# Phase-one pipeline of a fused transformer layer: separate q/k staging buffers and store semaphores, moved waits, redistributed mask conversion, and early activation-table loads

A Trainium2 kernel in raw Bass, reviewed for correctness before it was run.

## The reference

~~~python
import numpy as np
import jax
import jax.numpy as jnp
def _softmax(x, axis=-1):
    return jax.nn.softmax(x, axis=axis)
def _gelu(x):
    return jax.nn.gelu(x, approximate=True)
def _silu(x):
    return jax.nn.silu(x)
def _sigmoid(x):
    return jax.nn.sigmoid(x)
def _layernorm(x, axis=-1, eps=1e-05):
    m = jnp.mean(x, axis=axis, keepdims=True)
    v = jnp.var(x, axis=axis, keepdims=True)
    return (x - m) / jnp.sqrt(v + eps)
def _scatter_add(tgt, idx, src, axis=0):
    return tgt.at[idx].add(src)
def _segment_sum(src, seg, n):
    return jax.ops.segment_sum(src, seg, n)
kernel_name = 'mk_cond_seq_d1_seqx_r4_e2ad25'
def setup_inputs(seed: int=0):
    np.random.seed(seed)
    _w = jnp.asarray
    def _rec_inputs():
        import jax
        import jax.numpy as jnp
        _rk = jax.random.key(seed)
        x = -0.0005207 + 1.001 * jax.random.normal(jax.random.fold_in(_rk, 1), (2, 1024, 256), jnp.float32)
        _lenS = 1024 - jax.random.randint(jax.random.fold_in(_rk, 7), (2,), 0, max(1, 1024 // 4) + 1, jnp.int32)
        _lenS2 = 1024 - jax.random.randint(jax.random.fold_in(_rk, 8), (2,), 0, max(1, 1024 // 4) + 1, jnp.int32)
        itok_B_34_63 = jax.random.randint(jax.random.fold_in(_rk, 12), (2,), 34, 64, jnp.int32)
        fside_Bx16xSxS_0 = -1.47943e-05 + 1.00017 * jax.random.normal(jax.random.fold_in(_rk, 13), (2, 16, 1024, 1024), jnp.float32)
        _validS = jnp.arange(1024)[None, :] < _lenS[:, None]
        _validS2 = jnp.arange(1024)[None, :] < _lenS2[:, None]
        _causal = jnp.tril(jnp.ones((1024, 1024), dtype=bool))
        mask_Bx1xSxS_bk0 = jnp.logical_not(jnp.broadcast_to(_validS[:, None, None, :], (2, 1, 1024, 1024)))
        return (x, itok_B_34_63, fside_Bx16xSxS_0, mask_Bx1xSxS_bk0)
    x, itok_B_34_63, fside_Bx16xSxS_0, mask_Bx1xSxS_bk0 = _rec_inputs()
    def _L0_cond_setup():
        import jax, jax.numpy as jnp
        import numpy as np
        import math
        D_MODEL = 256
        N_HEAD = 16
        HEAD_DIM = D_MODEL // N_HEAD
        D_FF = 1024
        NUM_STEPS = 100.0
        RESCALE = 4000.0
        EPS = 1e-05
        def _sin_emb(t):
            half = D_MODEL // 2
            x = t.astype(jnp.float32) / NUM_STEPS * RESCALE
            freqs = jnp.exp(jnp.arange(half, dtype=jnp.float32) * (-math.log(10000.0) / (half - 1)))
            e = x[:, None] * freqs[None, :]
            return jnp.concatenate([jnp.sin(e), jnp.cos(e)], axis=-1)
        def _ln(x):
            m = jnp.mean(x, axis=-1, keepdims=True)
            v = jnp.var(x, axis=-1, keepdims=True)
            return (x - m) / jnp.sqrt(v + EPS)
        def _gelu2(x):
            return x * jax.nn.sigmoid(1.702 * x)
        key = jax.random.key(seed)
        ks = jax.random.split(key, 24)
        B, S, D, F = (4, 128, D_MODEL, D_FF)
        std = 0.02
        inp = {'src': jax.random.normal(ks[0], (B, S, D), dtype=jnp.float32), 'src_mask': jax.random.randint(ks[1], (B, 1, S, S), 0, 2).astype(bool), 'timestep': jax.random.randint(ks[2], (B,), 0, 100, dtype=jnp.int32), 'attention_bias': jax.random.normal(ks[3], (B, N_HEAD, S, S), dtype=jnp.float32), 'W_ada': jax.random.normal(ks[4], (D, 2 * D), dtype=jnp.float32) * std, 'b_ada': jnp.zeros((2 * D,), dtype=jnp.float32), 'Wq': jax.random.normal(ks[5], (D, D), dtype=jnp.float32) * std, 'bq': jnp.zeros((D,), dtype=jnp.float32), 'Wk': jax.random.normal(ks[6], (D, D), dtype=jnp.float32) * std, 'bk': jnp.zeros((D,), dtype=jnp.float32), 'Wv': jax.random.normal(ks[7], (D, D), dtype=jnp.float32) * std, 'bv': jnp.zeros((D,), dtype=jnp.float32), 'Wo': jax.random.normal(ks[8], (D, D), dtype=jnp.float32) * std, 'bo': jnp.zeros((D,), dtype=jnp.float32), 'W1': jax.random.normal(ks[9], (D, F), dtype=jnp.float32) * std, 'b1': jnp.zeros((F,), dtype=jnp.float32), 'W2': jax.random.normal(ks[10], (F, D), dtype=jnp.float32) * std, 'b2': jnp.zeros((D,), dtype=jnp.float32), 'g2': jnp.ones((D,), dtype=jnp.float32), 'beta2': jnp.zeros((D,), dtype=jnp.float32)}
        return inp
    _L0_cond_all = _L0_cond_setup()
    _L0_cond_in = {k: v for k, v in _L0_cond_all.items() if k in ('W_ada', 'b_ada', 'Wq', 'bq', 'Wk', 'bk', 'Wv', 'bv', 'Wo', 'bo', 'W1', 'b1', 'W2', 'b2', 'g2', 'beta2')}
    del _L0_cond_all
    return {'x': x, 'itok_B_34_63': itok_B_34_63, 'fside_Bx16xSxS_0': fside_Bx16xSxS_0, 'mask_Bx1xSxS_bk0': mask_Bx1xSxS_bk0, 'L0_cond_W_ada': _L0_cond_in['W_ada'], 'L0_cond_b_ada': _L0_cond_in['b_ada'], 'L0_cond_Wq': _L0_cond_in['Wq'], 'L0_cond_bq': _L0_cond_in['bq'], 'L0_cond_Wk': _L0_cond_in['Wk'], 'L0_cond_bk': _L0_cond_in['bk'], 'L0_cond_Wv': _L0_cond_in['Wv'], 'L0_cond_bv': _L0_cond_in['bv'], 'L0_cond_Wo': _L0_cond_in['Wo'], 'L0_cond_bo': _L0_cond_in['bo'], 'L0_cond_W1': _L0_cond_in['W1'], 'L0_cond_b1': _L0_cond_in['b1'], 'L0_cond_W2': _L0_cond_in['W2'], 'L0_cond_b2': _L0_cond_in['b2'], 'L0_cond_g2': _L0_cond_in['g2'], 'L0_cond_beta2': _L0_cond_in['beta2']}
def reference(x, itok_B_34_63, fside_Bx16xSxS_0, mask_Bx1xSxS_bk0, L0_cond_W_ada, L0_cond_b_ada, L0_cond_Wq, L0_cond_bq, L0_cond_Wk, L0_cond_bk, L0_cond_Wv, L0_cond_bv, L0_cond_Wo, L0_cond_bo, L0_cond_W1, L0_cond_b1, L0_cond_W2, L0_cond_b2, L0_cond_g2, L0_cond_beta2):
    import jax
    import jax.numpy as jnp
    def _L0_cond_ref(src, src_mask, timestep, attention_bias, W_ada, b_ada, Wq, bq, Wk, bk, Wv, bv, Wo, bo, W1, b1, W2, b2, g2, beta2):
        import jax, jax.numpy as jnp
        import numpy as np
        import math
        D_MODEL = 256
        N_HEAD = 16
        HEAD_DIM = D_MODEL // N_HEAD
        D_FF = 1024
        NUM_STEPS = 100.0
        RESCALE = 4000.0
        EPS = 1e-05
        def _sin_emb(t):
            half = D_MODEL // 2
            x = t.astype(jnp.float32) / NUM_STEPS * RESCALE
            freqs = jnp.exp(jnp.arange(half, dtype=jnp.float32) * (-math.log(10000.0) / (half - 1)))
            e = x[:, None] * freqs[None, :]
            return jnp.concatenate([jnp.sin(e), jnp.cos(e)], axis=-1)
        def _ln(x):
            m = jnp.mean(x, axis=-1, keepdims=True)
            v = jnp.var(x, axis=-1, keepdims=True)
            return (x - m) / jnp.sqrt(v + EPS)
        def _gelu2(x):
            return x * jax.nn.sigmoid(1.702 * x)
        B, S, D = src.shape
        emb = jax.nn.silu(_sin_emb(timestep)) @ W_ada + b_ada
        scale, shift = jnp.split(emb[:, None, :], 2, axis=-1)
        x = _ln(src) * (1.0 + scale) + shift
        q = (x @ Wq + bq).reshape(B, S, N_HEAD, HEAD_DIM).transpose(0, 2, 1, 3)
        k = (x @ Wk + bk).reshape(B, S, N_HEAD, HEAD_DIM).transpose(0, 2, 1, 3)
        v = (x @ Wv + bv).reshape(B, S, N_HEAD, HEAD_DIM).transpose(0, 2, 1, 3)
        scores = jnp.einsum('bhqd,bhkd->bhqk', q / math.sqrt(HEAD_DIM), k)
        scores = scores + attention_bias
        scores = jnp.where(src_mask, -jnp.inf, scores.astype(jnp.float32))
        probs = jax.nn.softmax(scores, axis=-1).astype(v.dtype)
        ctx = jnp.einsum('bhqk,bhkd->bhqd', probs, v)
        ctx = ctx.transpose(0, 2, 1, 3).reshape(B, S, D)
        x = x + (ctx @ Wo + bo)
        h = _ln(x) * g2 + beta2
        ff = _gelu2(h @ W1 + b1) @ W2 + b2
        return x + ff
    x = _L0_cond_ref(x, mask_Bx1xSxS_bk0, itok_B_34_63, fside_Bx16xSxS_0, L0_cond_W_ada, L0_cond_b_ada, L0_cond_Wq, L0_cond_bq, L0_cond_Wk, L0_cond_bk, L0_cond_Wv, L0_cond_bv, L0_cond_Wo, L0_cond_bo, L0_cond_W1, L0_cond_b1, L0_cond_W2, L0_cond_b2, L0_cond_g2, L0_cond_beta2)
    return x
_drawn_inputs = setup_inputs
def setup_inputs(seed=0):
    import zlib
    import numpy as np
    out = dict(_drawn_inputs(seed))
    spreads = {'L0_cond_b_ada': (0.0, 0.1),
     'L0_cond_bq': (0.0, 0.8),
     'L0_cond_bk': (0.0, 0.8),
     'L0_cond_bv': (0.0, 0.273),
     'L0_cond_bo': (0.0, 0.1),
     'L0_cond_b1': (0.0, 0.1),
     'L0_cond_b2': (0.0, 0.1),
     'L0_cond_g2': (1.0, 0.6),
     'L0_cond_beta2': (0.0, 0.79)}
    factors = {'fside_Bx16xSxS_0': 8.0, 'L0_cond_Wq': 8.0, 'L0_cond_Wk': 8.0, 'L0_cond_Wv': 3.413}
    for name, (base, spread) in spreads.items():
        noise = np.random.default_rng([zlib.crc32(name.encode()), seed]).standard_normal(out[name].shape)
        drawn = base * np.exp(spread * noise) if base else spread * noise
        out[name] = jnp.asarray(drawn.astype(out[name].dtype))
    for name, factor in factors.items():
        out[name] = (out[name] * factor).astype(out[name].dtype)
    return out
~~~

## The kernel before

This version passed the check below.

Parts that the change does not touch are left out, as marked.

~~~python
import math
from contextlib import ExitStack
import numpy as np
import concourse.bass as bass
from concourse import mybir
P = 128
B, S, D, H, F = 2, 1024, 256, 16, 1024
HD = D // H
U = B * H
T = S // P
DC = D // P
FC = F // P
GT = 4
GN = GT * P
NG = S // GN
QK = 2 * DC
VW = 32
QUADS = 4
QW = S // QUADS
PARTS = 4
PER_GROUP = 16 * (2 + 3)
STAGED = 4
EPS = 1e-5
MASKED = -3.0e38
NO_KEY = 1.5e38
PE_TILES = (2,)
DVE_MASKS = []
POOL_MASKS = [(t, half) for t in range(T) if t not in PE_TILES for half in range(2)
              if (t, half) not in [m[1:] for m in DVE_MASKS]]
ACT_TILES = ()
MAGIC = 1.5 * 2.0**23
TWO_PI_1 = 6.28125
TWO_PI_2 = round((2 * math.pi - TWO_PI_1) * 2**20) / 2**20
TWO_PI_3 = 2 * math.pi - TWO_PI_1 - TWO_PI_2
PI_BELOW = 3.1415925
F32 = mybir.dt.float32
F32R = mybir.dt.float32r
BF16 = mybir.dt.bfloat16
U8 = mybir.dt.uint8
I32 = mybir.dt.int32
ALU = mybir.AluOpType
ACT = mybir.ActivationFunctionType
def layer_kernel(nc, a, out):
    q_parts = nc.dram_tensor("q_parts", (U, 2, HD, S), F32, kind="Internal").ap()
    k_parts = nc.dram_tensor("k_parts", (U, 3, HD, S), F32, kind="Internal").ap()
    x1_dram = nc.dram_tensor("x1_dram", (B, S, D), F32, kind="Internal").ap()
    ctx = ExitStack()
    with ctx:
        def sb(name, shape, dt=F32):
            return ctx.enter_context(nc.sbuf_tensor(name, shape, dt))
        def sem(name):
            return ctx.enter_context(nc.semaphore(name))
# ... lines 53 to 57 left out
        def as_row(name, n):
            return a[name].rearrange("(o n) -> o n", o=1).broadcast_to([P, n])
        def as_columns(name):
            return a[name].rearrange("(c p) -> p c", p=P)
        def as_chunks(name):
            return a[name].rearrange("(c p) n -> p c n", p=P)
        early = ctx.enter_context(ExitStack())
        def early_sb(name, shape, dt=F32):
            return early.enter_context(nc.sbuf_tensor(name, shape, dt))
        ident = sb("ident", [P, P])
        ident_bf = sb("ident_bf", [P, P], BF16)
        v_all = sb("v_all", [P, U, T, HD])
# ... lines 70 to 80 left out
        w_2 = early_sb("w_2", [P, FC, D])
        neg_mask = early_sb("neg_mask", [P, B, T, S], BF16)
        ring = early_sb("ring", [P, T, S])
        big = early_sb("big", [P, 2, T, S])
        banks = ctx.enter_context(nc.psum_tensor("banks", [P, 8, 512], F32))
        big_words = big[:, :, :, :].rearrange("p a t s -> p (a t s)")
        taken = [0]
        def carve(*shape, dt=F32):
            n = int(np.prod(shape)) // (4 if dt == U8 else 1)
            flat = big_words[:, taken[0]:taken[0] + n]
            taken[0] += n
            assert taken[0] <= 2 * T * S
            if dt != F32:
                flat = flat.bitcast(dt)
            if len(shape) == 1:
                return flat
            names = "abc"[:len(shape)]
            sizes = dict(zip(names[1:], shape[1:]))
            return flat.rearrange(f"p ({' '.join(names)}) -> p {' '.join(names)}", **sizes)
        def over(row, n):
            return row.rearrange("p (o k) -> p o k", o=1).broadcast_to([P, n, row.shape[-1]])
        x1 = ctx_all
        xT = [carve(DC, GN) for _ in range(NG)]
        qk_f32 = [carve(GN) for _ in range(2)]
        qk_parts = [carve(2, GN, dt=F32R) for _ in range(2)]
        mask_u8 = [carve(T, S, dt=U8) for _ in range(B)]
        w_q, w_k, w_v = (carve(DC, D) for _ in range(3))
        w_ada = carve(DC, 2 * D)
        b_v = carve(D)
        b_ada = carve(2 * D)
        mod = carve(B, 2 * D)
        silu_wide = carve(DC * B, P)
        small = carve(32)
        freqs, b_q, b_k, b_qs = small[:, 0:1], small[:, 1:3], small[:, 3:5], small[:, 5:7]
        t_f, t_q, t_hi, t_lo = small[:, 8:10], small[:, 10:12], small[:, 12:14], small[:, 14:16]
        angle, turns, silu, e_neg = small[:, 16:20], small[:, 20:24], small[:, 24:28], small[:, 28:32]
        stats = carve(B, T, 6)
        mean_var = carve(B, T, 2)
        rstd = carve(B, T)
        consts_in, w_in, ffn_w_in = sem("consts_in"), sem("w_in"), sem("ffn_w_in")
        x_in_ready = [sem(f"x_in_ready{b}") for b in range(B)]
        x1_saved = sem("x1_saved")
        early_in, w_ada_in = sem("early_in"), sem("w_ada_in")
        mask_in, mask_done = [sem(f"mask_in{b}") for b in range(B)], sem("mask_done")
        angle_ready, sin_ready, en_ready = sem("angle_ready"), sem("sin_ready"), sem("en_ready")
        silu_ready, ada_ready = sem("silu_ready"), sem("ada_ready")
        var_ready, std_ready, x1_ready = sem("var_ready"), sem("std_ready"), sem("x1_ready")
        xT_ready, xT_saved = sem("xT_ready"), sem("xT_saved")
        qk_ready, qk_copied, qk_split = sem("qk_ready"), sem("qk_copied"), sem("qk_split")
        parts_saved = [sem(f"parts_saved{i}") for i in range(2)]
        v_ready, v_saved, b_qs_ready = sem("v_ready"), sem("v_saved"), sem("b_qs_ready")
        dve_step, pool_step, fixed_ready = sem("dve_step"), sem("pool_step"), sem("fixed_ready")
        bias_in = [sem(f"bias_in{t}") for t in range(T)]
        stacks_in = [sem(f"stacks_in{i}") for i in range(2)]
        def load_bias(sp, u, t):
            sp.dma_start(ring[:, t, :], a["bias"][u, t * P:(t + 1) * P, :]).then_inc(bias_in[t], 16)
        def load_stacks(sp, u, parity):
            for r in range(2):
                rows = slice(2 * HD * r, 2 * HD * (r + 1))
                for src, dst in ((q_parts[u, :, :, :], q_st), (k_parts[u, r:r + 2, :, :], k_st)):
                    sp.dma_start(dst[rows, parity, :].bitcast(F32), src.rearrange("a d s -> (a d) s"))\
                      .then_inc(stacks_in[parity], 16)
        early_loads = [(t_i[:, :], as_row("itok", B)), (freqs, a["freqs"].rearrange("(p o) -> p o", o=1))]
        const_loads = [
            (ident[:, :], a["ident"]), (b_ada, as_row("b_ada", 2 * D)), (b_q, as_columns("bq")),
            (b_k, as_columns("bk")), (b_v, as_row("bv", D)),
        ]
        b_1, b_1s = cols[:, 0:FC], cols[:, FC:2 * FC]
        g_2, beta_2 = cols[:, 2 * FC:2 * FC + DC], cols[:, 2 * FC + DC:]
        ffn_loads = [
            (w_o[:, :, :], as_chunks("Wo")), (w_1[:, :, :], as_chunks("W1")), (w_2[:, :, :], as_chunks("W2")),
            (b_1, as_columns("b1")),
            (g_2, as_columns("g2")), (beta_2, as_columns("beta2")),
        ]
        block = ctx.enter_context(nc.Block())
        @block.sync
        def _(sp):
# ... lines 158 to 165 left out
            for b in range(B):
                sp.dma_start(mask_u8[b], a["mask"][b, :, :].rearrange("(t p) k -> p t k", p=P))\
                  .then_inc(mask_in[b], 16)
            def store_x1(k):
                b, g = divmod(k, NG)
                sp.wait_ge(x1_ready, k + 1)
                sp.dma_start(x1_dram[b, g * GN:(g + 1) * GN, :].rearrange("(c p) d -> p c d", p=P),
                             x1[:, b, g * GT:(g + 1) * GT, :]).then_inc(x1_saved, 16)
            store_x1(0)
            for k in range(B * NG):
                b, g = divmod(k, NG)
                if k + 1 < B * NG:
                    store_x1(k + 1)
                if k == NG:
                    for i in range(2):
                        sp.wait_ge(parts_saved[i], 32 + PER_GROUP * NG)
                    sp.wait_ge(fixed_ready, 1)
                    load_stacks(sp, 0, 0)
                    load_stacks(sp, 1, 1)
                for n in range(QK):
                    sp.wait_ge(qk_split, 2 + QK * k + n + 1)
                    dst = (q_parts, k_parts)[n // DC]
                    first_head = b * H + (n % DC) * (H // DC)
                    for part in range((2, 3)[n // DC]):
                        sp.dma_start(dst[first_head:first_head + H // DC, part, :, g * GN:(g + 1) * GN],
                                     qk_parts[n % 2][:, part % 2, :].bitcast(F32))\
                          .then_inc(parts_saved[n % 2], 16)
            for i in range(2):
                sp.wait_ge(parts_saved[i], 32 + PER_GROUP * NG * B)
        @block.gpsimd
        def _(pool):
            for w, name in ((w_q, "Wq"), (w_k, "Wk"), (w_v, "Wv")):
                pool.dma_start(w, as_chunks(name)).then_inc(w_in, 16)
            pool.memset(q_st[:, :, :].bitcast(F32), 0.0)
            pool.memset(k_st[:, :, :].bitcast(F32), 0.0)
            pool.memset(v_st[:, :, :, :], 0.0).then_inc(pool_step, 1)
            pool.wait_ge(pool_step, 1)
            pool.memset(v_st[:, :, :, HD:HD + 1], 1.0).then_inc(fixed_ready, 1)
            pool.wait_ge(consts_in, 16 * len(const_loads))
            pool.tensor_copy(ident_bf[:, :], ident[:, :]).then_inc(fixed_ready, 1)
            for dst, src in ffn_loads:
                pool.dma_start(dst, src, allow_slow_non_contiguous=True).then_inc(ffn_w_in, 16)
        @block.scalar
        def _(act):
            act.wait_ge(angle_ready, 1)
            act.activation(silu, angle, ACT.Sin).then_inc(sin_ready, 1)
            act.wait_ge(sin_ready, 1)
            act.activation(e_neg, silu, ACT.Exp, scale=-1.0).then_inc(en_ready, 1)
            act.wait_ge(var_ready, 1)
            act.activation(rstd, mean_var[:, :, :, 1], ACT.Sqrt).then_inc(std_ready, 1)
            for t in range(T):
                load_bias(act, 0, t)
            def copy_xT(k):
                act.wait_ge(xT_ready, k + 1)
                for c in range(DC):
                    act.activation(xT[k % 2][:, c, :], banks[:, c, :], ACT.Copy).then_inc(xT_saved, 1)
            copy_xT(0)
            act.wait_ge(b_qs_ready, 1)
            for k in range(B * NG):
                b, g = divmod(k, NG)
                for n in range(QK):
                    act.wait_ge(qk_ready, QK * k + n + 1)
                    act.wait_ge(qk_split, QK * k + n + 1)
                    act.activation(qk_f32[n % 2], banks[:, 2 + n % 2, :], ACT.Identity,
                                   bias=(b_qs, b_k)[n // DC][:, n % DC:n % DC + 1],
                                   scale=(HD ** -0.5, 1.0)[n // DC]).then_inc(qk_copied, 1)
                if k + 1 < B * NG:
                    copy_xT(k + 1)
                act.wait_ge(mask_in[b], 16)
                for t in range(GT * g, GT * (g + 1)):
                    act.activation(neg_mask[:, b, t, :], mask_u8[b][:, t, :], ACT.Copy, scale=MASKED)\
                       .then_inc(mask_done, 1)
        @block.vector
        def _(dve):
            steps = [0]
            def step(instruction):
                instruction.then_inc(dve_step, 1)
                steps[0] += 1
                dve.wait_ge(dve_step, steps[0])
            dve.sem_inc(qk_split, 2)
            dve.sem_inc(v_saved, 2)
            for i in range(2):
                dve.sem_inc(parts_saved[i], 32)
            dve.wait_ge(early_in, 16 * len(early_loads))
            step(nc.vector.tensor_copy(t_f, t_i[:, :]))
            step(nc.vector.tensor_scalar(t_q, t_f, 0.01, None, ALU.mult))
            step(nc.vector.tensor_copy(t_bf[:, :], t_q))
            step(nc.vector.tensor_tensor(t_lo, t_q, t_bf[:, :], ALU.subtract))
            step(nc.vector.scalar_tensor_tensor(t_hi, t_bf[:, :], -100.0, t_f, ALU.mult, ALU.add))
            step(nc.vector.scalar_tensor_tensor(t_hi, t_lo, -100.0, t_hi, ALU.mult, ALU.add))
            step(nc.vector.scalar_tensor_tensor(t_q, t_hi, 0.01, t_q, ALU.mult, ALU.add))
            for c in range(DC):
                step(nc.vector.tensor_scalar(angle[:, c * B:(c + 1) * B], t_q, 4000.0, freqs,
                                             ALU.mult, ALU.mult))
            step(nc.vector.tensor_scalar(turns, angle, 1 / (2 * math.pi), None, ALU.mult))
            step(nc.vector.tensor_scalar(turns[:, B:], turns[:, B:], 0.25, None, ALU.add))
            step(nc.vector.tensor_scalar(turns, turns, MAGIC, None, ALU.add))
            step(nc.vector.tensor_scalar(turns, turns, -MAGIC, None, ALU.add))
            for part in (TWO_PI_1, TWO_PI_2, TWO_PI_3):
                step(nc.vector.scalar_tensor_tensor(angle, turns, -part, angle, ALU.mult, ALU.add))
            step(nc.vector.tensor_scalar(angle[:, B:], angle[:, B:], math.pi / 2, None, ALU.add))
            nc.vector.tensor_scalar(angle, angle, PI_BELOW, -PI_BELOW, ALU.min, ALU.max)\
              .then_inc(angle_ready, 1)
            def moments(b):
                dve.wait_ge(x_in_ready[b], 16)
                for t in range(T):
                    last = nc.vector.bn_stats(stats[:, b, t, :], x1[:, b, t, :])
                return last
            moments(0)
            dve.wait_ge(en_ready, 1)
            step(nc.vector.tensor_scalar(e_neg, e_neg, 1.0, None, ALU.add))
            step(nc.vector.reciprocal(e_neg, e_neg))
            step(nc.vector.tensor_tensor(silu, silu, e_neg, ALU.mult))
            nc.vector.tensor_copy(silu_wide, silu.rearrange("p (c o) -> p c o", o=1)
                                  .broadcast_to([P, DC * B, P])).then_inc(silu_ready, 1)
            dve.wait_ge(consts_in, 16 * len(const_loads))
            nc.vector.tensor_scalar(b_qs, b_q, HD ** -0.5, None, ALU.mult).then_inc(b_qs_ready, 1)
            step(moments(1))
            for b in range(B):
                for t in range(T):
                    last = nc.vector.bn_aggr(mean_var[:, b, t, :], stats[:, b, t, :])
            step(last)
            nc.vector.tensor_scalar(mean_var[:, :, :, 1], mean_var[:, :, :, 1], EPS, None, ALU.add)\
              .then_inc(var_ready, 1)
            for i in range(B):
                dve.wait_ge(ada_ready, i + 1)
                last = nc.vector.tensor_tensor(mod[:, i, :], banks[:, 6 + i, :], b_ada, ALU.add)
            step(last)
            step(nc.vector.tensor_scalar(mod[:, :, 0:D], mod[:, :, 0:D], 1.0, None, ALU.add))
            dve.wait_ge(std_ready, 1)
            step(nc.vector.reciprocal(rstd, rstd))
            def modulate(k):
                b, g = divmod(k, NG)
                tiles = range(g * GT, (g + 1) * GT)
                for t in tiles:
                    last = nc.vector.scalar_tensor_tensor(
                        x1[:, b, t, :], x1[:, b, t, :], mean_var[:, b, t, 0:1], mod[:, b, 0:D],
                        ALU.subtract, ALU.mult)
                step(last)
                for t in tiles:
                    last = nc.vector.scalar_tensor_tensor(
                        x1[:, b, t, :], x1[:, b, t, :], rstd[:, b, t:t + 1], mod[:, b, D:2 * D],
                        ALU.mult, ALU.add)
                last.then_inc(x1_ready, 1)
            modulate(0)
            for k in range(B * NG):
                b, g = divmod(k, NG)
                if k + 1 < B * NG:
                    modulate(k + 1)
                for n in range(QK):
                    dve.wait_ge(qk_copied, 2 + QK * k + n + 1)
                    dve.wait_ge(parts_saved[n % 2], 32 + PER_GROUP * k + 32 * (n // DC))
                    hi, lo = (qk_parts[n % 2][:, i, :] for i in range(2))
                    step(nc.vector.tensor_copy(hi, qk_f32[n % 2]))
                    nc.vector.tensor_tensor(lo, qk_f32[n % 2], hi.bitcast(F32), ALU.subtract)\
                      .then_inc(qk_split, 1)
                for i in range(2):
                    dve.wait_ge(v_ready, 2 * k + i + 1)
                    kt = g * GT + 2 * i
                    nc.vector.tensor_tensor(
                        v_all[:, b * H:(b + 1) * H, kt:kt + 2, :].rearrange("p h t d -> p t h d"),
                        banks[:, 4 + i, :].rearrange("p (t h d) -> p t h d", t=2, h=H),
                        over(b_v, 2).rearrange("p t (h d) -> p t h d", h=H),
                        ALU.add).then_inc(v_saved, 1)
        @block.tensor
        def _(pe):
            pe.sem_inc(xT_saved, DC)
            pe.sem_inc(qk_copied, 2)
            pe.wait_ge(silu_ready, 1)
            pe.wait_ge(w_ada_in, 16)
            for i in range(B):
                for c in range(DC):
                    last = nc.tensor.matmul(banks[:, 6 + i, :], silu_wide[:, c * B + i, :], w_ada[:, c, :],
                                            start=(c == 0), stop=(c == DC - 1))
                last.then_inc(ada_ready, 1)
            pe.wait_ge(consts_in, 16 * len(const_loads))
            pe.wait_ge(w_in, 16 * 3)
            def transpose_x1(k):
                b, g = divmod(k, NG)
                pe.wait_ge(x1_ready, k + 1)
                pe.wait_ge(xT_saved, DC * k + DC)
                for c in range(DC):
                    for i in range(GT):
                        last = nc.tensor.transpose(banks[:, c, i * P:(i + 1) * P],
                                                   x1[:, b, g * GT + i, c * P:(c + 1) * P], ident[:, :])
                last.then_inc(xT_ready, 1)
            transpose_x1(0)
            for k in range(B * NG):
                pe.wait_ge(xT_saved, DC * k + 2 * DC)
                for n in range(QK):
                    w, c = (w_q, w_k)[n // DC], n % DC
                    pe.wait_ge(qk_copied, QK * k + n + 1)
                    for kc in range(DC):
                        last = nc.tensor.matmul(banks[:, 2 + n % 2, :], w[:, kc, c * P:(c + 1) * P],
                                                xT[k % 2][:, kc, :], start=(kc == 0), stop=(kc == DC - 1))
                    last.then_inc(qk_ready, 1)
                if k + 1 < B * NG:
                    transpose_x1(k + 1)
                for i in range(2):
                    pe.wait_ge(v_saved, 2 * k + i + 1)
                    for j in range(2):
                        t = 2 * i + j
                        for kc in range(DC):
                            last = nc.tensor.matmul(banks[:, 4 + i, j * D:(j + 1) * D],
                                                    xT[k % 2][:, kc, t * P:(t + 1) * P], w_v[:, kc, :],
                                                    start=(kc == 0), stop=(kc == DC - 1))
                    last.then_inc(v_ready, 1)
        masked = sem("masked")
# ... lines 374 to 385 left out
        LEAD = 2
        HALF = T // 2
        def save_raw(act, u):
            act.wait_ge(pv_done, u + 3)
            act.wait_ge(back_ready, u + 1)
            act.activation(raw_ctx[:, :], banks[:, 6, 0:QW], ACT.Copy).then_inc(raw_saved, 1)
        def back(pe, u):
            pe.wait_ge(raw_saved, u + 2)
            pe.wait_ge(ctx_stored, u + 1)
            for i in range(QW // P):
                last = nc.tensor.transpose(banks[:, 7, i * P:(i + 1) * P],
                                           raw_ctx[:, i * P:(i + 1) * P], ident[:, :])
            last.then_inc(back_ready, 1)
        def normalise(dve, u):
# ... lines 400 to 429 left out
        def _(pool):
            def head(u, parity):
                for t in range(T):
# ... lines 433 to 437 left out
                    pool.tensor_tensor(
                        ring[:, t, keys], ring[:, t, keys],
                        neg_mask[:, bass.ds(u // H, 1), t, keys].rearrange("p o k -> p (o k)"),
                        ALU.add).then_inc(masked, len(halves))
            pool.wait_ge(mask_done, T)
            head_pairs(pool, 0, H, head)
            pool.wait_ge(mask_done, T * B)
            head_pairs(pool, H, U, head)
        @block.vector
        def _(dve):
# ... lines 448 to 461 left out
            def head(u, parity, normalises=True, ahead=True):
                for t in range(T):
# ... lines 464 to 476 left out
                    for step, tile, half in DVE_MASKS:
                        if step == t:
                            keys = slice(half * S // 2, (half + 1) * S // 2)
                            dve.wait_ge(bias_in[tile], 16 * u + 16)
                            nc.vector.tensor_tensor(
                                ring[:, tile, keys], ring[:, tile, keys],
                                neg_mask[:, bass.ds(u // H, 1), tile, keys].rearrange("p o k -> p (o k)"),
                                ALU.add).then_inc(dve_masked, 1)
            dve.wait_ge(x1_saved, 16 * NG * B)
            dve.sem_inc(ctx_stored, 1)
# ... lines 487 to 496 left out
        def _(act):
# ... lines 498 to 501 left out
            def head(u, parity, saves=True, ahead=True):
                for t in range(T):
# ... lines 504 to 511 left out
                    if t == 4:
                        act.activation(
                            v_st[:, parity, :, 0:HD],
                            v_all[:, bass.ds(u, 1), :, :].rearrange("p o t d -> p (o t) d"),
                            ACT.Copy).then_inc(v_staged, 1)
                    for half in range(2 if t in ACT_TILES else 1):
                        act.wait_ge(pt_ready[half], T * half + T * u + t + 1)
                        act.activation(pts[parity][:, half * HALF:(half + 1) * HALF, t * P:(t + 1) * P],
                                       banks[:, 4 + half, :].rearrange("p (k q) -> p k q", k=HALF),
                                       ACT.Copy).then_inc(pt_saved[half], 1)
            act.sem_inc(raw_saved, 1)
            for i in range(2):
# ... lines 524 to 532 left out
        def _(pe):
            def scores(u, parity, t):
# ... lines 535 to 538 left out
                for c in range(S // 512):
# ... lines 540 to 543 left out
                    if by_pe:
                        mask = neg_mask[:, bass.ds(u // H, 1), t, c * 512:(c + 1) * 512]
                        last = nc.tensor.matmul(banks[:, s + c, :], ident_bf[:, :],
                                                mask.rearrange("p o k -> p (o k)"), start=False, stop=True)
                last.then_inc(scores_ready, 1)
            def transposes(u, t):
                pe.wait_ge(probs_ready, T * u + t + 1)
                for half in range(2):
                    pe.wait_ge(pt_saved[half], T * u + t + 1)
                    for k in range(HALF):
                        kt = half * HALF + k
                        last = nc.tensor.transpose(banks[:, 4 + half, k * P:(k + 1) * P],
                                                   ring[:, t, kt * P:(kt + 1) * P], ident[:, :])
                    last.then_inc(pt_ready[half], 1)
            def values(u, parity, kt):
# ... lines 559 to 569 left out
            def head(u, parity, ahead=True, before=1):
                for t in range(T):
# ... lines 572 to 578 left out
                    if before >= 1:
                        values(u - 1, 1 - parity, t)
            pe.sem_inc(pt_ready[1], T)
            pe.sem_inc(pv_done, 2)
            pe.sem_inc(back_ready, 1)
            pe.wait_ge(xT_saved, DC + DC * NG * B)
            scores(0, 0, 0)
            pe.wait_ge(qk_copied, 2 + QK * NG * B)
            scores(0, 0, 1)
            pe.wait_ge(v_saved, 2 + 2 * NG * B)
            pe.wait_ge(fixed_ready, 2)
            pe.wait_ge(mask_done, T * B)
            for i in range(2):
                pe.wait_ge(parts_saved[i], 32 + PER_GROUP * NG * B)
            head(0, 0, before=0)
            head(1, 1, before=1)
            head_pairs(pe, 2, U - 2, lambda u, parity: head(u, parity, before=2))
            head(U - 2, 0, before=2)
            head(U - 1, 1, ahead=False, before=2)
            back(pe, U - 2)
            for kt in range(T):
                values(U - 1, 1, kt)
        early.close()
        gated_1 = [sb(f"gated_1_{part}", [P, FC, GN], F32R) for part in ("hi", "lo")]
        w_1_hi, w_2_hi = sb("w_1_hi", [P, DC, F], F32R), sb("w_2_hi", [P, FC, D], F32R)
        w_o_hi, w_o_lo = sb("w_o_hi", [P, DC, D], F32R), sb("w_o_lo", [P, DC, D], F32R)
        w_1_lo, w_2_lo = sb("w_1_lo", [P, DC, F], F32R), sb("w_2_lo", [P, FC, D], F32R)
        sig = sb("sig", [P, 2, GN])
        unsplit = sb("unsplit", [P, STAGED, GN])
        spare = sb("spare", [P, GN])
        hT_hi, hT_lo = (sb(f"hT_{part}", [P, B, NG * DC, GN], F32R) for part in ("hi", "lo"))
        gated_0 = [sb(f"gated_0_{part}", [P, FC, GN], F32R) for part in ("hi", "lo")]
        b_o, b_2 = sb("b_o", [P, D])[:, :], sb("b_2", [P, D])[:, :]
        stats3, mean_var3 = sb("stats3", [P, B * T, 6]), sb("mean_var3", [P, B * T, 2])
        rstd3, shift3 = sb("rstd3", [P, B * T]), sb("shift3", [P, B * T])
        gated_hi, gated_lo = zip(gated_0, gated_1)
        ctxT_hi = q_st[:, :, :].rearrange("p a (c n) -> p (a c) n", n=GN)
        ctxT_lo = k_st[:, :, :].rearrange("p a (c n) -> p (a c) n", n=GN)
        x2 = v_all[:, :, :, :].rearrange("p u t d -> p (u t d)").rearrange("p (b t d) -> p b t d", b=B, t=T)
        xn = ctx_all
# ... lines 619 to 631 left out
        GROUPS = B * NG
        UP_BANKS = 4
        EXACT = ((0, 0), (0, 1), (1, 0))
        def of_batch(tensor, b, first, n):
            return tensor[:, bass.ds(b, 1), first:first + n, :].rearrange("p o t d -> p (o t) d")
        @block.sync
        def _(sp):
# ... lines 639 to 647 left out
            with sp.Fori(0, B) as b:
                for g in range(NG):
                    sp.wait_ge(y_ready, 2 + 2 * NG * b + 2 * g + 2)
                    sp.dma_start(out[b, g * GN:(g + 1) * GN, :].rearrange("(c p) d -> p c d", p=P),
                                 of_batch(x2, b, g * GT, GT)).then_inc(stored, 16)
            sp.wait_ge(stored, 16 * B * NG)
        @block.gpsimd
        def _(pool):
            pool.wait_ge(rows_in, 32)
            def add_rows(k, row, done):
                x2_g = x2[:, k // NG, (k % NG) * GT:(k % NG + 1) * GT, :]
                pool.tensor_tensor(x2_g, x2_g, over(row, GT), ALU.add).then_inc(done, 1)
            for k in range(NG):
                pool.wait_ge(x1_back[0], 16)
# ... lines 662 to 670 left out
            for k in range(GROUPS):
                pool.wait_ge(xn_ready, k + 1)
                add_rows(k, b_2, x2_biased)
            pool.sem_inc(gated_split, STAGED)
            with pool.Fori(0, B) as b:
                for g in range(NG):
# ... lines 677 to 682 left out
        def _(act):
            act.wait_ge(ffn_w_in, 16 * len(ffn_loads))
            act.wait_ge(masked, len(POOL_MASKS) * U)
            act.wait_ge(scores_ready, T * U)
            act.activation(w_o_hi[:, :, :], w_o[:, :, :], ACT.Copy).then_inc(w_hi_ready, 1)
            save_raw(act, U - 1)
            def copy_ctxT(k):
                act.wait_ge(ctxT_ready, k + 1)
                for c in range(DC):
                    i = DC * (k % NG) + c
                    act.activation(ctxT_hi[:, i, :], banks[:, i, :], ACT.Copy).then_inc(ctxT_hi_ready, 1)
            def normalise_x2(k):
                b, g = divmod(k, NG)
                tiles = range(GT * k, GT * (k + 1))
                act.wait_ge(var3_ready, k + 1)
                act.activation(rstd3[:, tiles[0]:tiles[-1] + 1], mean_var3[:, tiles[0]:tiles[-1] + 1, 1],
                               ACT.Sqrt).then_inc(std3_ready, 1)
                act.wait_ge(shift3_ready, k + 1)
                for t in tiles:
                    last = act.activation(xn[:, b, t - b * T, :], x2[:, b, t - b * T, :], ACT.Identity,
                                          scale=rstd3[:, t:t + 1], bias=shift3[:, t:t + 1])
                last.then_inc(xn_ready, 1)
            def copy_hT(k):
                act.wait_ge(hT_ready, k + 1)
                for c in range(DC):
                    i = DC * (k % NG) + c
                    if k > 0:
                        act.wait_ge(hT_split, DC * (k - 1) + c + 1)
                    for dst in (unsplit[:, c, :], hT_hi[:, k // NG, i, :]):
                        last = act.activation(dst, banks[:, 4 * (k // NG) + i, :], ACT.Identity,
                                              scale=g_2[:, c:c + 1], bias=beta_2[:, c:c + 1])
                    last.then_inc(hT_saved, 1)
            def split_weight(hi, w):
                act.activation(hi[:, :, :], w[:, :, :], ACT.Copy).then_inc(w_hi_ready, 1)
            copy_ctxT(0)
            copy_ctxT(1)
            split_weight(w_1_hi, w_1)
            copy_ctxT(2)
            normalise_x2(0)
            copy_ctxT(3)
            split_weight(w_2_hi, w_2)
            normalise_x2(1)
            copy_hT(0)
            normalise_x2(2)
            copy_hT(1)
            normalise_x2(3)
            copy_hT(2)
            copy_hT(3)
            act.wait_ge(b_1s_ready, 1)
            act.sem_inc(sig_ready, 2)
            with act.Fori(0, B) as b:
                for n in range(NG * FC + 1):
                    done = FC * NG * b + n
                    if n < NG * FC:
                        act.wait_ge(up_ready, done + 1)
                        act.wait_ge(gated_ready, UP_BANKS + done - 2 + 1)
                        act.activation(sig[:, n % 2, :], banks[:, n % UP_BANKS, :], ACT.Sigmoid, scale=1.702,
                                       bias=b_1s[:, n % FC:n % FC + 1]).then_inc(sig_ready, 1)
                    if n > 0:
                        g, f = divmod(n - 1, FC)
                        act.wait_ge(gated_ready, UP_BANKS + done)
                        act.activation(gated_hi[g][:, f, :], unsplit[:, f % STAGED, :], ACT.Copy)\
                           .then_inc(gated_hi_ready, 1)
        @block.vector
        def _(dve):
# ... lines 748 to 758 left out
            def add_and_norm(k):
                b, g = divmod(k, NG)
                dve.wait_ge(x1_biased, k + 1)
                for i in range(2):
                    dve.wait_ge(proj_ready, 2 * k + i + 1)
                    pair = x2[:, b, g * GT + 2 * i:g * GT + 2 * i + 2, :]
                    nc.vector.tensor_tensor(
                        pair, banks[:, 4 + 2 * g + i, :].rearrange("p (c d) -> p c d", c=2), pair,
                        ALU.add).then_inc(x2_ready, 1)
                    dve.wait_ge(x2_ready, 4 + 2 * k + i + 1)
                    for c in range(2):
                        t = g * GT + 2 * i + c
                        last = nc.vector.bn_stats(stats3[:, b * T + t, :], x2[:, b, t, :])
                step(last)
                tiles = range(b * T + g * GT, b * T + (g + 1) * GT)
                for t in tiles:
                    last = nc.vector.bn_aggr(mean_var3[:, t, :], stats3[:, t, :])
                step(last)
                variance = mean_var3[:, tiles[0]:tiles[-1] + 1, 1]
                nc.vector.tensor_scalar(variance, variance, EPS, None, ALU.add).then_inc(var3_ready, 1)
                dve.wait_ge(std3_ready, k + 1)
                root = rstd3[:, tiles[0]:tiles[-1] + 1]
                step(nc.vector.reciprocal(root, root))
                nc.vector.scalar_tensor_tensor(shift3[:, tiles[0]:tiles[-1] + 1],
# ... lines 783 to 799 left out
            split_ctxT(1)
            nc.vector.tensor_scalar(b_1s, b_1, 1.702, None, ALU.mult).then_inc(b_1s_ready, 1)
            add_and_norm(0)
            split_ctxT(2)
# ... lines 804 to 812 left out
            with dve.Fori(0, B) as b:
                for g in range(NG):
                    for f in range(FC):
# ... lines 816 to 818 left out
                        nc.vector.scalar_tensor_tensor(unsplit[:, f % STAGED, :], banks[:, f % UP_BANKS, :],
                                                       b_1[:, f:f + 1], sig[:, f % 2, :],
                                                       ALU.add, ALU.mult).then_inc(gated_ready, 1)
                for g in range(NG):
                    dve.wait_ge(x2_biased, NG * b + g + 1)
                    for i in range(2):
                        dve.wait_ge(down_ready, 2 * NG * b + 2 * g + i + 1)
                        pair = of_batch(x2, b, g * GT + 2 * i, 2)
                        nc.vector.tensor_tensor(
                            pair, banks[:, UP_BANKS + i, :].rearrange("p (c d) -> p c d", c=2), pair,
                            ALU.add).then_inc(y_ready, 1)
        @block.tensor
        def _(pe):
# ... lines 832 to 913 left out
_INS = {
# ... lines 915 to 920 left out
def kernel(**inputs):
# ... lines 922 to 930 left out
    aps = {n: nc.dram_tensor(f"in_{n}", v.shape, mybir.dt.from_np(v.dtype), kind="ExternalInput").ap()
           for n, v in arrays.items()}
    out = nc.dram_tensor("out_x", (B, S, D), F32, kind="ExternalOutput").ap()
# ... lines 934 to 937 left out
~~~

## The change

The change removes stalls from the projection phase and hides activation-table switches. Each of the four q/k column blocks gets its own hi/lo staging buffer and store semaphore, so a split waits only for its own block's stores from the previous group. The modulation add, the weight wait and the `xT` waits move next to first use, and mask conversion is packed six tiles at a time into the first three groups. Activations of Exp, Sqrt and Sigmoid are issued ahead of need, so each table is resident when the critical path reaches it.

~~~diff
--- before.py
+++ after.py
@@ -12,14 +12,15 @@
 FC = F // P
 GT = 4
 GN = GT * P
 NG = S // GN
+MASKS_BESIDE = -(-B * S // P // (B * NG - 1))
 QK = 2 * DC
 VW = 32
 QUADS = 4
 QW = S // QUADS
 PARTS = 4
-PER_GROUP = 16 * (2 + 3)
+STORED = (2, 3)
 STAGED = 4
 EPS = 1e-5
 MASKED = -3.0e38
 NO_KEY = 1.5e38
@@ -101,9 +102,9 @@
             return row.rearrange("p (o k) -> p o k", o=1).broadcast_to([P, n, row.shape[-1]])
         x1 = ctx_all
         xT = [carve(DC, GN) for _ in range(NG)]
         qk_f32 = [carve(GN) for _ in range(2)]
-        qk_parts = [carve(2, GN, dt=F32R) for _ in range(2)]
+        qk_parts = [carve(2, GN, dt=F32R) for _ in range(QK)]
         mask_u8 = [carve(T, S, dt=U8) for _ in range(B)]
         w_q, w_k, w_v = (carve(DC, D) for _ in range(3))
         w_ada = carve(DC, 2 * D)
         b_v = carve(D)
@@ -126,9 +127,9 @@
         silu_ready, ada_ready = sem("silu_ready"), sem("ada_ready")
         var_ready, std_ready, x1_ready = sem("var_ready"), sem("std_ready"), sem("x1_ready")
         xT_ready, xT_saved = sem("xT_ready"), sem("xT_saved")
         qk_ready, qk_copied, qk_split = sem("qk_ready"), sem("qk_copied"), sem("qk_split")
-        parts_saved = [sem(f"parts_saved{i}") for i in range(2)]
+        parts_saved = [sem(f"parts_saved{i}") for i in range(QK)]
         v_ready, v_saved, b_qs_ready = sem("v_ready"), sem("v_saved"), sem("b_qs_ready")
         dve_step, pool_step, fixed_ready = sem("dve_step"), sem("pool_step"), sem("fixed_ready")
         bias_in = [sem(f"bias_in{t}") for t in range(T)]
         stacks_in = [sem(f"stacks_in{i}") for i in range(2)]
@@ -139,8 +140,10 @@
                 rows = slice(2 * HD * r, 2 * HD * (r + 1))
                 for src, dst in ((q_parts[u, :, :, :], q_st), (k_parts[u, r:r + 2, :, :], k_st)):
                     sp.dma_start(dst[rows, parity, :].bitcast(F32), src.rearrange("a d s -> (a d) s"))\
                       .then_inc(stacks_in[parity], 16)
+        def stored_parts(n, groups):
+            return 16 * STORED[n // DC] * (1 + groups)
         early_loads = [(t_i[:, :], as_row("itok", B)), (freqs, a["freqs"].rearrange("(p o) -> p o", o=1))]
         const_loads = [
             (ident[:, :], a["ident"]), (b_ada, as_row("b_ada", 2 * D)), (b_q, as_columns("bq")),
             (b_k, as_columns("bk")), (b_v, as_row("bv", D)),
@@ -176,23 +179,23 @@
                 b, g = divmod(k, NG)
                 if k + 1 < B * NG:
                     store_x1(k + 1)
                 if k == NG:
-                    for i in range(2):
-                        sp.wait_ge(parts_saved[i], 32 + PER_GROUP * NG)
+                    for n in range(QK):
+                        sp.wait_ge(parts_saved[n], stored_parts(n, NG))
                     sp.wait_ge(fixed_ready, 1)
                     load_stacks(sp, 0, 0)
                     load_stacks(sp, 1, 1)
                 for n in range(QK):
                     sp.wait_ge(qk_split, 2 + QK * k + n + 1)
                     dst = (q_parts, k_parts)[n // DC]
                     first_head = b * H + (n % DC) * (H // DC)
-                    for part in range((2, 3)[n // DC]):
+                    for part in range(STORED[n // DC]):
                         sp.dma_start(dst[first_head:first_head + H // DC, part, :, g * GN:(g + 1) * GN],
-                                     qk_parts[n % 2][:, part % 2, :].bitcast(F32))\
-                          .then_inc(parts_saved[n % 2], 16)
-            for i in range(2):
-                sp.wait_ge(parts_saved[i], 32 + PER_GROUP * NG * B)
+                                     qk_parts[n][:, part % 2, :].bitcast(F32))\
+                          .then_inc(parts_saved[n], 16)
+            for n in range(QK):
+                sp.wait_ge(parts_saved[n], stored_parts(n, NG * B))
         @block.gpsimd
         def _(pool):
             for w, name in ((w_q, "Wq"), (w_k, "Wk"), (w_v, "Wv")):
                 pool.dma_start(w, as_chunks(name)).then_inc(w_in, 16)
@@ -230,12 +233,15 @@
                                    bias=(b_qs, b_k)[n // DC][:, n % DC:n % DC + 1],
                                    scale=(HD ** -0.5, 1.0)[n // DC]).then_inc(qk_copied, 1)
                 if k + 1 < B * NG:
                     copy_xT(k + 1)
-                act.wait_ge(mask_in[b], 16)
-                for t in range(GT * g, GT * (g + 1)):
-                    act.activation(neg_mask[:, b, t, :], mask_u8[b][:, t, :], ACT.Copy, scale=MASKED)\
-                       .then_inc(mask_done, 1)
+                for i in range(*[min(MASKS_BESIDE * j, T * B) for j in (k, k + 1)]):
+                    if i % T == 0:
+                        act.wait_ge(mask_in[i // T], 16)
+                    act.activation(neg_mask[:, i // T, i % T, :], mask_u8[i // T][:, i % T, :], ACT.Copy,
+                                   scale=MASKED).then_inc(mask_done, 1)
+                if k == B * NG - 2:
+                    act.activation(e_neg, e_neg, ACT.Exp)
         @block.vector
         def _(dve):
             steps = [0]
             def step(instruction):
@@ -243,10 +249,10 @@
                 steps[0] += 1
                 dve.wait_ge(dve_step, steps[0])
             dve.sem_inc(qk_split, 2)
             dve.sem_inc(v_saved, 2)
-            for i in range(2):
-                dve.sem_inc(parts_saved[i], 32)
+            for n in range(QK):
+                dve.sem_inc(parts_saved[n], stored_parts(n, 0))
             dve.wait_ge(early_in, 16 * len(early_loads))
             step(nc.vector.tensor_copy(t_f, t_i[:, :]))
             step(nc.vector.tensor_scalar(t_q, t_f, 0.01, None, ALU.mult))
             step(nc.vector.tensor_copy(t_bf[:, :], t_q))
@@ -286,18 +292,17 @@
                     last = nc.vector.bn_aggr(mean_var[:, b, t, :], stats[:, b, t, :])
             step(last)
             nc.vector.tensor_scalar(mean_var[:, :, :, 1], mean_var[:, :, :, 1], EPS, None, ALU.add)\
               .then_inc(var_ready, 1)
-            for i in range(B):
-                dve.wait_ge(ada_ready, i + 1)
-                last = nc.vector.tensor_tensor(mod[:, i, :], banks[:, 6 + i, :], b_ada, ALU.add)
-            step(last)
-            step(nc.vector.tensor_scalar(mod[:, :, 0:D], mod[:, :, 0:D], 1.0, None, ALU.add))
             dve.wait_ge(std_ready, 1)
             step(nc.vector.reciprocal(rstd, rstd))
             def modulate(k):
                 b, g = divmod(k, NG)
                 tiles = range(g * GT, (g + 1) * GT)
+                if g == 0:
+                    dve.wait_ge(ada_ready, b + 1)
+                    step(nc.vector.tensor_tensor(mod[:, b, :], banks[:, 6 + b, :], b_ada, ALU.add))
+                    step(nc.vector.tensor_scalar(mod[:, b, 0:D], mod[:, b, 0:D], 1.0, None, ALU.add))
                 for t in tiles:
                     last = nc.vector.scalar_tensor_tensor(
                         x1[:, b, t, :], x1[:, b, t, :], mean_var[:, b, t, 0:1], mod[:, b, 0:D],
                         ALU.subtract, ALU.mult)
@@ -313,10 +318,10 @@
                 if k + 1 < B * NG:
                     modulate(k + 1)
                 for n in range(QK):
                     dve.wait_ge(qk_copied, 2 + QK * k + n + 1)
-                    dve.wait_ge(parts_saved[n % 2], 32 + PER_GROUP * k + 32 * (n // DC))
-                    hi, lo = (qk_parts[n % 2][:, i, :] for i in range(2))
+                    dve.wait_ge(parts_saved[n], stored_parts(n, k))
+                    hi, lo = (qk_parts[n][:, i, :] for i in range(2))
                     step(nc.vector.tensor_copy(hi, qk_f32[n % 2]))
                     nc.vector.tensor_tensor(lo, qk_f32[n % 2], hi.bitcast(F32), ALU.subtract)\
                       .then_inc(qk_split, 1)
                 for i in range(2):
@@ -338,9 +343,8 @@
                     last = nc.tensor.matmul(banks[:, 6 + i, :], silu_wide[:, c * B + i, :], w_ada[:, c, :],
                                             start=(c == 0), stop=(c == DC - 1))
                 last.then_inc(ada_ready, 1)
             pe.wait_ge(consts_in, 16 * len(const_loads))
-            pe.wait_ge(w_in, 16 * 3)
             def transpose_x1(k):
                 b, g = divmod(k, NG)
                 pe.wait_ge(x1_ready, k + 1)
                 pe.wait_ge(xT_saved, DC * k + DC)
@@ -349,14 +353,16 @@
                         last = nc.tensor.transpose(banks[:, c, i * P:(i + 1) * P],
                                                    x1[:, b, g * GT + i, c * P:(c + 1) * P], ident[:, :])
                 last.then_inc(xT_ready, 1)
             transpose_x1(0)
+            pe.wait_ge(w_in, 16 * 3)
             for k in range(B * NG):
-                pe.wait_ge(xT_saved, DC * k + 2 * DC)
                 for n in range(QK):
                     w, c = (w_q, w_k)[n // DC], n % DC
                     pe.wait_ge(qk_copied, QK * k + n + 1)
                     for kc in range(DC):
+                        if n == 0:
+                            pe.wait_ge(xT_saved, DC + DC * k + kc + 1)
                         last = nc.tensor.matmul(banks[:, 2 + n % 2, :], w[:, kc, c * P:(c + 1) * P],
                                                 xT[k % 2][:, kc, :], start=(kc == 0), stop=(kc == DC - 1))
                     last.then_inc(qk_ready, 1)
                 if k + 1 < B * NG:
@@ -587,10 +593,10 @@
             scores(0, 0, 1)
             pe.wait_ge(v_saved, 2 + 2 * NG * B)
             pe.wait_ge(fixed_ready, 2)
             pe.wait_ge(mask_done, T * B)
-            for i in range(2):
-                pe.wait_ge(parts_saved[i], 32 + PER_GROUP * NG * B)
+            for n in range(QK):
+                pe.wait_ge(parts_saved[n], stored_parts(n, NG * B))
             head(0, 0, before=0)
             head(1, 1, before=1)
             head_pairs(pe, 2, U - 2, lambda u, parity: head(u, parity, before=2))
             head(U - 2, 0, before=2)
@@ -713,8 +719,9 @@
                                               scale=g_2[:, c:c + 1], bias=beta_2[:, c:c + 1])
                     last.then_inc(hT_saved, 1)
             def split_weight(hi, w):
                 act.activation(hi[:, :, :], w[:, :, :], ACT.Copy).then_inc(w_hi_ready, 1)
+            act.activation(rstd3[:, 0:1], ident[:, 0:1], ACT.Sqrt)
             copy_ctxT(0)
             copy_ctxT(1)
             split_weight(w_1_hi, w_1)
             copy_ctxT(2)
@@ -725,8 +732,9 @@
             copy_hT(0)
             normalise_x2(2)
             copy_hT(1)
             normalise_x2(3)
+            act.activation(sig[:, 0, 0:1], ident[:, 0:1], ACT.Sigmoid)
             copy_hT(2)
             copy_hT(3)
             act.wait_ge(b_1s_ready, 1)
             act.sem_inc(sig_ready, 2)
~~~

## The check

The check is the build for the chip, then a run in the instruction-level simulator with its race detector on. The run must end, and the outputs must be finite and agree with the reference within bounds. The ways it can end:

A. it passes
B. a data race: two accesses to the same memory (SBUF, PSUM or DRAM) that nothing orders, a PSUM bank conflict among them
C. a semaphore race: a wait that different increments can meet, or an increment or clear that is not ordered with a wait and can change what the wait sees
D. deadlock or hang: instructions wait on each other for ever, whether the build finds the cycle, the simulator stops, or the run times out
E. NaN or inf turns up in an output or on the way
F. wrong values: finite, but they differ from the reference by more than the check allows
G. a read of memory that was never written or still holds another tile's data, or an access out of bounds
H. the build refuses the kernel: no space, an operand or instruction that the hardware rules do not allow, or a check of the builder such as low-precision accumulation
I. the chip stops the program with an error

## The review, before the run

**Space in `big`.** Four `qk_parts` take 4096 words instead of 2048. Running totals: `xT` 2048, `qk_f32` 3072, `qk_parts` 7168, `mask_u8` 11264, `w_q/k/v` 12800, `w_ada` 13824, `b_v` 14080, `b_ada` 14592, `mod` 15616, `silu_wide` 16128, `small` 16160, `stats` 16256, `mean_var` 16288, `rstd` 16304. The limit is 16384, so the assert in `carve` holds.

**Reuse of `big` as `pts`.** This is the riskiest overlay, because offsets moved and DVE may write the half that ACT does not copy. Before `head(0, 0)`, PE waits for all four `parts_saved[n]`, for `mask_done` at 16, for `v_saved`, and for `qk_copied` at 2 + 16. Later `pts` writes follow PE's `pt_ready`, so they come after the stores' reads, the mask reads and the bias reads.

**`parts_saved` counts.** The initial DVE increment is 32 for q and 48 for k. Each group adds 16·2 or 16·3, which matches `16 * STORED[n // DC] * (1 + groups)`. The DVE wait at group k equals everything issued so far, since SP issues group k only after `qk_split`. The SP wait at `k == NG` and the PE wait are also exact totals, so no partial DMA count can satisfy them.

**SP/DVE cycle.** `store_x1(k + 1)` needs `modulate(k + 1)`, which DVE runs before the splits of k. DVE's store wait at k needs only SP's trip k − 1. There is no cycle.

**Masks.** `-B * S // P` is −16 and −16 // 3 is −6, so `MASKS_BESIDE` is 6. The ranges are 0–5, 6–11, 12–15 and empty, which gives sixteen increments. Order is batch-major, so Pool's `mask_done` wait at 8 still means batch 0 is complete. `mask_in[0]` is awaited at i = 0 and `mask_in[1]` at i = 8.

**`mod`.** Each half is computed when g == 0, after `ada_ready` reaches b + 1. Both instructions go through `step`, so the following reads are ordered. `consts_in` was awaited earlier, so `b_ada` is present. Bank 7 is now read during trip k = 1, but PE does not reuse banks 6 and 7 until attention, which follows the later `x1_ready` waits.

**`xT_saved`.** PE adds 2 at the start and ACT adds one per chunk. The wait `DC + DC * k + kc + 1` therefore means chunk kc of group k is copied. For n > 0, both chunks were already awaited at n = 0. Bank 2 is still guarded by `qk_copied`, and ACT may be reading bank 1 meanwhile, a different bank. The `w_in` wait moved past a transpose that reads only `x1` and `ident`.

**Exp preload on `e_neg`.** DVE's last read of `e_neg` precedes `var_ready`, which ACT has awaited. The input is a sigmoid value, so the result is finite. DVE may overwrite this place later as `pts[1]`. PE awaits the k = 3 `qk_copied` increments, which follow this activation on ACT's in-order queue.

**Sqrt preload on `rstd3`.** This place deserves the least trust, because `rstd3` may share addresses with closed early tensors and some allocation lines are not shown. It follows `save_raw(act, U - 1)`, which waits for `pv_done` at U + 2. With the initial 2 from PE, that covers the last head's value matmuls and so every read of `pts` and `ring`. The input `ident` is persistent and holds 0 or 1. The real Sqrt overwrites column 0 before `std3_ready`.

**Sigmoid preload on `sig`.** It runs later on ACT, after the same waits. DVE reads `sig` only against `sig_ready`, which the preload does not increment, and ACT overwrites the whole row first. It follows the last Sqrt; the copies after it use Identity. The Trainium skill's "ScalarE: Activation LUTs" says cheap functions such as copy and identity sit in every table set.

**Numerics.** No formula that reaches an output changed. k still stores hi, lo, hi through `part % 2`. Two more semaphores stay far below 256, the number on the core, of which some are reserved.

Chances: A 91%, B 4%, C 1%, D 1%, E 0.5%, F 0.5%, G 0.5%, H 1%, I 0.5%.

Forecast: A.

## The result

The version passed the check.

## Why

Two runs are shown, the version before the change and the version after it, and both passed. No run has a part left out, so every slip named below is not run.

**Space.** Four `qk_parts` of 1024 words take 4096 words where two took 2048. The carve total reaches 16304 words, and `assert taken[0] <= 2 * T * S` allows 16384. Eighty words remain, so one more staging buffer of this size would have stopped the build at that assert.

**Staging buffers.** SP's store DMAs read block n's buffer and DVE rewrites it one group later. `dve.wait_ge(parts_saved[n], stored_parts(n, k))` orders the two. DVE's first increment is 32 for the q blocks and 48 for the k blocks. Each group adds 32 or 48, so the threshold at group k is 16·STORED·(1 + k), the whole of what has been issued. Because it is the full total, a partly finished DMA cannot meet it. Keeping the old starting 32 for a k block would have left DVE waiting for 48 at k = 0, while SP waits on `qk_split` before it stores that block.

**Overlay of `big`.** Blocks 2 and 3 occupy words 5120 to 7167, which attention reuses if `pts` lies over `big`; its definition is among the left-out lines. PE now waits `for n in range(QK)` before `head(0, 0, before=0)`, and the copies into `pts` follow PE's `pt_ready`. With `range(2)` left there, that wait would not have covered the k stores. The wait at `k == NG`, ahead of `load_stacks`, needed the same widening, since it protects the DRAM reads of `k_parts`.

**`xT`.** PE starts the semaphore at DC = 2 and ACT adds one per chunk, so `DC + DC * k + kc + 1` is met exactly when chunk kc of group k has been copied. Without the leading DC, the matmuls could have run two chunks early. The blocks after n = 0 and the v matmuls need no wait, because n = 0 already waited for both chunks.

**`mod`.** Bank 7 is now read inside `modulate(2)`, in DVE's trip k = 1. The PE instructions shown for this phase write banks 0 to 5 after the `ada` matmuls. PE also waits for the third `x1_ready` before it transposes group 2, so attention cannot reach the bank first. Both writes to `mod` go through `step`, and `steps[0]` is counted in call order, so the moved steps keep matching numbers.

**Masks.** The ranges are 0–5, 6–11, 12–15 and empty: sixteen increments, batch 0 first. Pool's `pool.wait_ge(mask_done, T)` therefore still means that batch 0 is complete.

**Early activations.** `e_neg` holds a sigmoid value that no other instruction shown reads again, and its exponential is finite. The q/k copies of group 3 follow on ACT, and PE awaits all of them before `head(0, 0, before=0)`. The Sqrt call comes after `save_raw(act, U - 1)`, which waits for `pv_done` at 34, and it reads only `ident`. The real Sqrt rewrites column 0 of `rstd3` before `std3_ready` rises. The Sigmoid call does not touch `sig_ready`, so the counts that DVE's waits, in lines left out, are matched against do not change. Placed before the attention waits, the Sigmoid call could have written into early memory still in use.

**Not settled.** The addresses of `rstd3` and `sig`, and the places where the value matmuls raise `pv_done`, are in lines left out or in the allocator. That these writes are harmless rests on the visible waits and on the pass. The gain in time is not shown at all.

## On a chip

By the Trainium skill's "ScalarE activation tables: per-element evaluation and per-set limits", the back end places table loads per block by greedy longest run, so the pass does not show whether the early activations move a load to where they stand, or save time on a chip. Nothing shown is a run on a chip.

## The review in hindsight

The forecast was right. The deciding step was recomputing the semaphore totals per block: "The initial DVE increment is 32 for q and 48 for k", set against the wait of 16·STORED·(1 + groups). It was followed by the check that each wait is an exact total. The carve sum, 16304 of 16384, closed the risk that the larger staging would trip the assert in `carve`.

The review also traced the three early activations to what orders them, and did not treat them as harmless because their results are unused. It gave `rstd3` the least trust; `sig` is the one whose memory may belong to closed early tensors.

One statement was weaker than it looked: "Two more semaphores stay far below 256" came without a count. The pass shows that the build accepted the number, not how far below the limit it lies; the total was asserted rather than worked out.

## What to carry to other kernels

When a shared staging buffer is split into one per block, recompute the starting increment, the per-trip increment and every wait on the semaphore, including the waits in later phases that reuse the memory. An activation issued only to bring in a table is still a read and a write: check that its operands are initialised and finite, that nobody still uses the destination, and that it raises no semaphore a consumer waits on. When a wait is moved next to first use, state what its threshold means with the starting increment included.
